# A change to a kernel

A Trainium2 kernel in Tile for eight cores. Each change is traced through the code before it is run; then its result is given, and at the end why.

## The inputs

From the reference program:

~~~python
kernel_name = 'mk_adj_resnorm_d2_adj_128_ddecc1'
def setup_float32(seed: int = 0):
    np.random.seed(seed)
    _w = jnp.asarray
    def _rec_inputs():
        import jax
        import jax.numpy as jnp
        _gk = jax.random.key(0)
        x = -0.0005207 + 1.001 * jax.random.normal(jax.random.fold_in(_gk, 1), (3327, 128), jnp.float32)
        _a = jax.random.bernoulli(jax.random.fold_in(_gk, 2), 0.00120228, (3327, 3327))
        _a = jnp.logical_or(_a, jnp.eye(3327, dtype=bool))
        _af = _a.astype(jnp.float32)
        _af = _af * jax.random.uniform(jax.random.fold_in(_gk, 3), (3327, 3327), jnp.float32, 0.05, 1)
        adj = _af
        return x, adj
    x, adj = _rec_inputs()
    def _L0_gnn_setup():
        import jax, jax.numpy as jnp
        import numpy as np
        N = 16384
        IN_DIM = 128
        OUT_DIM = 128
        def _message(X, A, W):
            deg = jnp.sum(A, axis=1, keepdims=True)
            A_norm = A / jnp.where(deg > 0, deg, 1.0)
            return A_norm @ X @ W
        key = jax.random.key(0)
        k1, k2, k3, k4 = jax.random.split(key, 4)
        X = jax.random.normal(k1, (N, IN_DIM), dtype=jnp.float32)
        A = jax.random.uniform(k2, (N, N), dtype=jnp.float32)
        W_in = jax.random.normal(k3, (IN_DIM, OUT_DIM), dtype=jnp.float32) / np.sqrt(IN_DIM)
        W_out = jax.random.normal(k4, (IN_DIM, OUT_DIM), dtype=jnp.float32) / np.sqrt(IN_DIM)
        return {'X': X, 'A': A, 'W_in': W_in, 'W_out': W_out}
    _L0_gnn_all = _L0_gnn_setup()
    _L0_gnn_in = {k: v for k, v in _L0_gnn_all.items() if k in ('W_in', 'W_out', )}
    del _L0_gnn_all
    def _L1_gnn_setup():
        import jax, jax.numpy as jnp
        import numpy as np
        N = 1024
        D = 128
        H = 8
        key = jax.random.key(0)
        ks = jax.random.split(key, 7)
        s = (D * H) ** (-0.5)
        return {'x': jax.random.normal(ks[0], (N, D), dtype=jnp.float32), 'spatial_encoding': jax.random.normal(ks[1], (N, N), dtype=jnp.float32), 'edge_encoding': jax.random.normal(ks[2], (N, N), dtype=jnp.float32), 'Wq': jax.random.normal(ks[3], (D * H, D), dtype=jnp.float32) * s, 'Wk': jax.random.normal(ks[4], (D * H, D), dtype=jnp.float32) * s, 'Wv': jax.random.normal(ks[5], (D * H, D), dtype=jnp.float32) * s, 'Wo': jax.random.normal(ks[6], (D, D * H), dtype=jnp.float32) * s}
    _L1_gnn_all = _L1_gnn_setup()
    _L1_gnn_in = {k: v for k, v in _L1_gnn_all.items() if k in ('Wq', 'Wk', 'Wv', 'Wo', )}
    del _L1_gnn_all
    return {
        "x": x,
        "adj": adj,
        "L0_gnn_W_in": _L0_gnn_in["W_in"],
        "L0_gnn_W_out": _L0_gnn_in["W_out"],
        "L1_gnn_Wq": _L1_gnn_in["Wq"],
        "L1_gnn_Wk": _L1_gnn_in["Wk"],
        "L1_gnn_Wv": _L1_gnn_in["Wv"],
        "L1_gnn_Wo": _L1_gnn_in["Wo"],
    }
def setup_inputs():
    return {k: jnp.asarray(v).astype(jnp.bfloat16) for k, v in setup_float32(0).items()}
~~~

## The kernel

This version passes the check below. Parts that the changes do not touch are left out, as marked.

~~~python
import math
from contextlib import ExitStack
import concourse.bass as bass
from concourse import mybir
from concourse.masks import make_identity
BF = mybir.dt.bfloat16
F32 = mybir.dt.float32
ACT = mybir.ActivationFunctionType
ALU = mybir.AluOpType
N = 3327
D = 128
NT = 26
RW = 416
EPS = 1e-5
SCALE = float(D) ** -0.5
GROUPS = [list(range(8))]
CHUNKS = [(0, 4), (4, 4), (8, 4), (12, 4), (16, 4), (20, 4), (24, 2)]
HR = [(0, 105), (105, 104), (209, 104), (313, 104)]
FR = [(0, 104), (104, 104), (208, 104), (312, 105)]
HEAD_ELEMS = N * 8
BASE = 1024
FLAT = 428032
SAFE = (30.0 / (1.02 * D * SCALE)) ** 2
BMAX = math.exp(40.0)
def input_shard_spec():
    return {}
def kernel(tc, ins, outs):
# ... lines 28 to 39 left out
    with ExitStack() as st:
        cst = st.enter_context(tc.tile_pool(name="cst", bufs=1))
        dram = st.enter_context(tc.tile_pool(name="dram", bufs=1, space=bass.MemoryType.DRAM))
        qd = dram.tile([FLAT], BF, name="qd")
        kd = dram.tile([FLAT], BF, name="kd")
        vd = dram.tile([FLAT], BF, name="vd")
        od = dram.tile([2 * FLAT], BF, name="od")
        bg = [dram.tile([8, 128, NT * 16 * n], BF, name=f"bg{k}") for k, (_, n) in enumerate(CHUNKS)]
        bnd_in = dram.tile([1024], F32, name="bnd_in")
        bnd_out = dram.tile([8 * 1024], F32, name="bnd_out")
        identb = cst.tile([128, 128], BF, name="identb")
        identf = cst.tile([128, 128], F32, name="identf")
        x1f = cst.tile([105, 4, D], F32, name="x1f")
        woT = cst.tile([128, 8, D], BF, name="woT")
        wTb = cst.tile([128, NT * 128], BF, name="wTb")
        wT = wTb[:, 0:3072].rearrange("p (a b) -> p a b", a=3)
        xT = cst.tile([128, 417], BF, name="xT")
        mhalf = cst.tile([128, 4], F32, name="mhalf")
        mineb = cst.tile([128, NT * 416], BF, name="mineb")
        mine = [mineb[:, NT * 16 * c0:NT * 16 * (c0 + n)].rearrange("p (t c) -> p t c", t=NT) for c0, n in CHUNKS]
        wsq = cst.tile([128, 2], F32, name="wsq")
        bext = cst.tile([128, 2, 8], F32, name="bext")
        nc.vector.memset(bext[:], 1.0)
        rng = cst.tile([128, 1456], BF, name="rng")
        x1b = cst.tile([105, 4, D], BF, name="x1b")
        mv = cst.tile([105, 4, 2], F32, name="mv")
        ve = cst.tile([105, 4], F32, name="ve")
        rstd = cst.tile([105, 4], F32, name="rstd")
        z = rng[0:105, 0:1024].bitcast(F32).rearrange("p (f c) -> p f c", f=4)
        unsafe = cst.tile([1, 1], mybir.dt.int32, name="unsafe")
        vaug = [cst.tile([128, NT, 4, 32], BF, name=f"vaug{i}") for i in range(2)]
        kpad = cst.tile([128, NT, 4, 32], BF, name="kpad")
        qpad = cst.tile([128, NT, 4, 32], BF, name="qpad")
        kt = [cst.tile([128, NT * 128], BF, name=f"kt{i}") for i in range(2)]
        qt = [cst.tile([128, NT * 128], BF, name=f"qt{i}") for i in range(2)]
        head = ExitStack()
        hp = head.enter_context(tc.tile_pool(name="hp", bufs=1))
        hps = head.enter_context(tc.tile_pool(name="hps", bufs=1, space=bass.MemoryType.PSUM))
        ar = [hp.tile([105, NT * 128], BF, name=f"ar{a}") for a in range(4)]
        aw = hp.tile([128, NT, 418], BF, name="aw")
        xs = hp.tile([128, NT, D + 1], BF, name="xs")
        w0 = hp.tile([128, 2, D], BF, name="w0")
        wnat = hp.tile([128, 3, 8, D], BF, name="wnat")
        warm = hp.tile([128, 512], BF, name="warm")
        at = hp.tile([128, NT, 417], BF, name="at")
        xr = hp.tile([105, 4, D], BF, name="xr")
        onec = hp.tile([128, 1], BF, name="onec")
        ones4 = hp.tile([128, 4], BF, name="ones4")
# ... lines 88 to 129 left out
        py0 = hps.tile([108, 3, D + 1], F32, name="py")
        wps = hps.tile([128, 512], F32, name="mm")
        pw0 = hps.tile([128, 512], F32, name="pw0")
        pw = [None] + [hps.tile([128, 512], F32, name=f"pw{i}") for i in range(1, 4)]
        for i in range(20):
            nc.tensor.matmul(wps[:], lhsT=warm[:, 0:128], rhs=warm[:], start=True, stop=True)
        yi = hp.tile([128, 417], BF, name="yi")
        yo_w = hp.tile([128, 418], BF, name="yo_w")
        yo = hp.tile([128, 417], BF, name="yo")
# ... lines 139 to 141 left out
        def wt_transpose(i, eng=None):
            pt = hps.tile([128, 1024], BF, name="tr", bufs=2) if i < 2 else hps.tile([128, 1024], BF, name="pw3")
            for b in range(8):
                nc.tensor.transpose(pt[:, b * 128:(b + 1) * 128], wnat[:, i, b, :], identb[:])
            dst, src = wT[:, i, :].rearrange("c (j h) -> c h j", h=8), pt[:].rearrange("c (h j) -> c h j", h=8)
            if eng is None:
                nc.scalar.copy(out=dst, in_=src)
            else:
                eng.tensor_copy(out=dst, in_=src)
        nc.gpsimd.memset(kpad[:], 0.0)
        def inv_deg(ps, n, R):
            m = hp.tile([109, 3, 2], F32, name="dm", bufs=5)
            nc.vector.tensor_scalar(out=m[0:R, 0:n, 0:1], in0=ps[0:R, 0:n, D:D + 1], scalar1=0.0, scalar2=None, op0=ALU.is_le)
            nc.vector.scalar_tensor_tensor(out=m[0:R, 0:n, 1:2], in0=ps[0:R, 0:n, D:D + 1], scalar=0.0, in1=m[0:R, 0:n, 0:1], op0=ALU.max, op1=ALU.add)
            nc.vector.reciprocal(m[0:R, 0:n, 1:2], m[0:R, 0:n, 1:2])
            return m
        def scaled(ps, i, m, R):
            yn = hp.tile([109, D], BF, name="yn", bufs=8)
            nc.vector.tensor_scalar(out=yn[0:R, :], in0=ps[0:R, i, 0:D], scalar1=m[0:R, i, 1:2], scalar2=None, op0=ALU.mult)
            return yn
        def at_block(a, dve=(), gs=(0, 1, 2), banks=("tr", "tr", "tr")):
            l0, R = HR[a]
            for gi in gs:
                t0, tn = ((0, 9), (9, 9), (18, 8))[gi]
                pt = hps.tile([128, 9, 106], BF, name=banks[gi], bufs=2 if banks[gi] == "tr" else 1)
                for t in range(tn):
                    nc.tensor.transpose(pt[:, t, 0:R], ar[a][0:R, bass.ds(t0 + t, 128, step=NT)], identb[0:R, 0:R])
                if gi in dve:
                    nc.vector.tensor_copy(out=at[:, t0:t0 + tn, l0:l0 + R], in_=pt[:, 0:tn, 0:R])
                else:
                    nc.scalar.copy(out=at[:, t0:t0 + tn, l0:l0 + R], in_=pt[:, 0:tn, 0:R])
        def in_block(a, ts=range(NT)):
            l0, R = HR[a]
            dst = py0[0:R, 0, :] if a == 0 else pyb[0:R, a - 1, :]
            for t in ts:
                nc.tensor.matmul(dst, lhsT=at[:, t, l0:l0 + R], rhs=xs[:, t, :], start=(t == 0), stop=(t == NT - 1))
        def in_flip(a, yn):
            l0, R = HR[a]
            pt = hps.tile([128, 9, 106], BF, name=("tr", "mm", "pw0", "pw2")[a], bufs=1 if a else 2)
            nc.tensor.transpose(pt[:, 0, 0:R], yn[0:R, :], identb[0:R, 0:R])
            nc.vector.tensor_copy(out=yi[:, l0:l0 + R], in_=pt[:, 0, 0:R])
        FW = [(0, 109), (109, 103), (212, 103), (315, 103)]
        def out_block(i, ts):
            l0, R = FW[i]
            for t in ts:
                nc.tensor.matmul((pw0 if i == 0 else pw[i])[0:R, 0:D + 1], lhsT=aw[:, t, l0:l0 + R], rhs=xs[:, t, :], start=(t == 0), stop=(t == NT - 1))
        def out_flip(i, yn):
            l0, R = FW[i]
            pt = hps.tile([128, 9, 110], BF, name="tr", bufs=2)
            nc.tensor.transpose(pt[:, 0, 0:R], yn[0:R, :], identb[0:R, 0:R])
            nc.vector.tensor_copy(out=yo_w[:, l0:l0 + R], in_=pt[:, 0, 0:R])
        def ln_stats(fs):
            ln_sums(fs, ln_mm(fs))
        def ln_mm(fs):
            pzs = []
            pz3 = hps.tile([128, 3, D], F32, name="pw1") if len(fs) > 1 else None
            for f in fs:
                l0, R = HR[f]
                pz = hps.tile([128, 512], F32, name="mm") if f == 0 else pz3[:, f - 1, :]
                nc.tensor.matmul(pz[0:R, 0:D], lhsT=yi[:, l0:l0 + R], rhs=w0[:, 0, :], start=True, stop=False)
                nc.tensor.matmul(pz[0:R, 0:D], lhsT=yo[:, l0:l0 + R], rhs=w0[:, 1, :], start=False, stop=True)
                pzs.append(pz)
            return pzs
        def ln_sums(fs, pzs):
            bss = []
            for f, pz in zip(fs, pzs):
                R = HR[f][1]
                nc.vector.tensor_tensor(out=z[0:R, f, :], in0=pz[0:R, 0:D], in1=xr[0:R, f, :], op=ALU.add)
            for f in fs:
                R = HR[f][1]
                bs = hp.tile([105, 6], F32, name="bs", bufs=4)
                nc.vector.bn_stats(out=bs[0:R, :], in_=z[0:R, f, :])
                bss.append(bs)
            for f, bs in zip(fs, bss):
                R = HR[f][1]
                nc.vector.bn_aggr(out=mv[0:R, f, :], in_=bs[0:R, :])
        def ln_rstd(f0, f1):
            nc.vector.tensor_scalar(out=ve[:, f0:f1], in0=mv[:, f0:f1, 1], scalar1=EPS, scalar2=None, op0=ALU.add)
            nc.gpsimd.tensor_tensor(out=rstd[:, f0:f1], in0=ve[:, f0:f1], in1=mhalf[0:105, f0:f1], op=ALU.pow)
        def ln_x1(f):
            l0, R = HR[f]
            nc.vector.tensor_scalar(out=x1b[0:R, f, :], in0=z[0:R, f, :], scalar1=mv[0:R, f, 0:1], scalar2=rstd[0:R, f:f + 1],
                                    op0=ALU.subtract, op1=ALU.mult)
        def ln_xt(f):
            l0, R = HR[f]
            pt = hps.tile([128, 1024], BF, name="pw0")
            nc.tensor.transpose(pt[:, 0:R], x1b[0:R, f, :], identb[0:R, 0:R])
            nc.vector.tensor_copy(out=xT[:, l0:l0 + R], in_=pt[:, 0:R])
        def make_mine(k):
            c0, n = CHUNKS[k]
            nc.scalar.activation(out=mine[k].rearrange("p a (t b) -> p a t b", b=16),
                                 in_=at[:, :, 1:417].rearrange("p a (b t) -> p a t b", t=NT)[:, :, c0:c0 + n, :], func=ACT.Exp, scale=2.0)
        def qkv_dma(f, i, sb):
            l0, R = HR[f]
            dst = (qd, kd, vd)[i]
            nc.sync.dma_start(out=dst[bass.ds(pid * 128 + l0 * 1024, R * 1024)].rearrange("(p f) -> p f", f=1024), in_=sb[0:R, :])
        def dview(t, hg, parts, p0, elems, o=0):
            return bass.AP(t[:].tensor, t[:].offset + BASE + HEAD_ELEMS * 4 * hg + 208 * p0 + o, [[208, parts], [HEAD_ELEMS, 4], [1, elems]])
        def qkv_first(i, eng=None):
            l0, R = HR[0]
            sb = hp.tile([105, 1024], BF, name="qkvsb", bufs=3)
            for h in range(2):
                pz = hps.tile([128, 512], F32, name=("mm", "pw0")[h])
                nc.tensor.matmul(pz[0:R, :], lhsT=xT[:, l0:l0 + R], rhs=wT[:, i, h * 512:(h + 1) * 512], start=True, stop=True)
                if eng is None:
                    nc.vector.tensor_copy(out=sb[0:R, h * 512:(h + 1) * 512], in_=pz[0:R, :])
                else:
                    nc.scalar.copy(out=sb[0:R, h * 512:(h + 1) * 512], in_=pz[0:R, :])
            qkv_dma(0, i, sb)
        mk3 = cst.tile([1, 2], BF, name="mk3")
        kvc = [cst.tile([128, 4, 208], BF, name=f"kvc{i}") for i in range(3)]
        def fill_v(hg, eng=nc.gpsimd):
            src = kvc[2][:].rearrange("p r (t h) -> p r t h", h=8)
            for p1, t0, t1 in ((128, 0, NT - 1), (127, NT - 1, NT)):
                eng.tensor_copy(out=vaug[hg % 2][0:p1, t0:t1, :, 0:8].rearrange("p t r h -> p r t h"), in_=src[0:p1, :, t0:t1, :])
        def pad_kq(t0, t1, eng=nc.vector):
            for dst, src in ((kpad, kvc[0]), (qpad, kvc[1])):
                eng.tensor_copy(out=dst[:, t0:t1, :, 0:8].rearrange("p t r h -> p r t h"),
                                in_=src[:].rearrange("p r (t h) -> p r t h", h=8)[:, :, t0:t1, :])
        def load_kqv(hg):
            for i, src in enumerate((kd, qd, vd) if hg else (kd, qd)):
                nc.sync.dma_start(out=kvc[i][:], in_=dview(src, hg, 128, 0, 208))
            if hg == 0:
                pad_kq(0, 4)
            else:
                pad_kq(0, NT, nc.gpsimd)
            if hg > 0:
                fill_v(hg)
        def transpose_kq(hg, is_q, t0, pool=None):
            src = qpad if is_q else kpad
            n = min(4, NT - t0)
            pt = hps.tile([128, 1024], BF, name="tr", bufs=2) if pool else ps.tile([128, 1024], BF, name="acc")
            for t in range(n):
                nc.tensor.transpose(pt[:, t * 128:(t + 1) * 128], src[:, t0 + t, :, :].rearrange("p r h -> p (r h)"), identb[:])
            if is_q:
                nc.vector.tensor_copy(
                    out=qt[hg % 2][:, t0 * 128:(t0 + n) * 128].rearrange("p (r t b) -> p t r b", r=8, t=n),
                    in_=pt[:, 0:n * 128].rearrange("p (t r b) -> p t r b", t=n, r=8))
            else:
                nc.vector.tensor_copy(out=kt[hg % 2][:, t0 * 128:(t0 + n) * 128], in_=pt[:, 0:n * 128])
        order = tc.manual_schedule(engines={mybir.EngineType.PE, mybir.EngineType.DVE, mybir.EngineType.Activation, mybir.EngineType.Pool})
        order.__enter__()
        q0 = pw0[:, 0:D + 1].unsqueeze(1)
        sq = hp.tile([128, 1024], F32, name="sq")
# ... lines 286 to 290 left out
        for i in range(2):
            nc.scalar.activation(out=sq[:], in_=wnat[:, i, :, :].rearrange("p a b -> p (a b)"), func=ACT.Square, accum_out=wsq[:, i:i + 1])
        for t0, t1 in ((0, 7), (7, 14), (14, 20)):
            for i in range(4):
# ... lines 295 to 307 left out
        ms = [hp.tile([109, 3, 2], F32, name="dm", bufs=5) for _ in range(3)]
# ... lines 309 to 322 left out
        pyb = hps.tile([108, 3, D + 1], F32, name="py")
# ... lines 324 to 343 left out
        nc.vector.tensor_scalar(out=ve[:, 1:4], in0=mv[:, 1:4, 1], scalar1=EPS, scalar2=None, op0=ALU.add)
        nc.sync.dma_start(out=kvc[2][:], in_=dview(vd, 0, 128, 0, 208))
        order.__exit__(None, None, None)
        nc.gpsimd.memset(vaug[1][:], 0.0)
        nc.gpsimd.memset(vaug[1][:, 0:NT - 1, :, 8:9], 1.0)
        nc.gpsimd.affine_select(out=vaug[1][:, NT - 1, :, 8:9].rearrange("p r h -> p (r h)"), in_=ones4[:], compare_op=ALU.is_ge, fill=0.0,
                                base=126, pattern=[[0, 4]], channel_multiplier=-1)
        nc.gpsimd.dma_start(out=od[0:512].unsqueeze(0), in_=warm[0:1, :])
        nc.gpsimd.dma_start(out=od[512:1024].unsqueeze(0), in_=warm[0:1, :])
        nc.gpsimd.dma_start(out=od[FLAT - 1152:FLAT - 640].unsqueeze(0), in_=warm[0:1, :])
        nc.gpsimd.dma_start(out=od[FLAT - 640:FLAT - 128].unsqueeze(0), in_=warm[0:1, :])
        make_identity(nc, identf[:])
        head.close()
        main = ExitStack()
        mp = main.enter_context(tc.tile_pool(name="mp", bufs=1, reuse_waits="tile"))
        ps = main.enter_context(tc.tile_pool(name="ps", bufs=2, space=bass.MemoryType.PSUM, reuse_waits="tile"))
        flag = {}
        def wo_load():
            flag["wo"] = mp.tile([128, 1024], BF, name="orow")
            with tc.issue_after(flag["sp"].ins):
                nc.sync.dma_start(out=flag["wo"][:], in_=ins["L1_gnn_Wo"][:, :])
        def wo_flip():
            pt = ps.tile([128, 1024], BF, name="acc")
            for b in range(8):
                nc.tensor.transpose(pt[:, b * 128:(b + 1) * 128], flag["wo"][:, b * 128:(b + 1) * 128], identb[:])
            nc.vector.tensor_copy(out=woT[:], in_=pt[:].rearrange("p (b c) -> p b c", b=8))
        def b_range(k, j):
            op = (ALU.max, ALU.min)[j]
            src = mine[k].rearrange("p t c -> p (t c)")
            o = 0
            n = NT * 16 * CHUNKS[k][1]
            for _ in range(3):
                n //= 2
                nc.vector.tensor_tensor(out=rng[:, o:o + n], in0=src[:, 0:n], in1=src[:, n:2 * n], op=op)
                src = rng[:, o:o + n]
                o += n
            nc.vector.tensor_reduce(out=bext[:, j, k:k + 1], in_=src, op=op, axis=mybir.AxisListType.X)
        def weigh():
            bm = mp.tile([128, 4], F32, name="bm")
            nc.vector.tensor_reduce(out=bm[:, 0:1], in_=bext[:, 0, :], op=ALU.max, axis=mybir.AxisListType.X)
            nc.vector.tensor_reduce(out=bm[:, 1:2], in_=bext[:, 1, :], op=ALU.min, axis=mybir.AxisListType.X)
            nc.vector.reciprocal(bm[:, 2:3], bm[:, 1:2])
            nc.vector.tensor_tensor(out=bm[:, 3:4], in0=bm[:, 0:1], in1=bm[:, 2:3], op=ALU.max)
            flag["bm"] = bm
        def weigh2():
            bm = flag["bm"]
            pt = ps.tile([128, 512], F32, name="acc")
            for i in range(2):
                nc.tensor.transpose(pt[0:1, i * 128:(i + 1) * 128], wsq[:, i:i + 1], identf[:])
            nc.tensor.transpose(pt[0:1, 256:384], bm[:, 3:4], identf[:])
            wm = mp.tile([1, 8], F32, name="wm")
            nc.vector.tensor_reduce(out=wm[0:1, 0:3], in_=pt[0:1, 0:384].rearrange("p (a b) -> p a b", a=3), op=ALU.max, axis=mybir.AxisListType.X)
            nc.vector.tensor_tensor(out=wm[0:1, 3:4], in0=wm[0:1, 0:1], in1=wm[0:1, 1:2], op=ALU.mult)
            nc.vector.tensor_scalar(out=wm[0:1, 4:5], in0=wm[0:1, 3:4], scalar1=SAFE, scalar2=None, op0=ALU.is_le)
            nc.vector.tensor_scalar(out=wm[0:1, 5:6], in0=wm[0:1, 2:3], scalar1=BMAX, scalar2=None, op0=ALU.is_le)
            nc.vector.tensor_tensor(out=wm[0:1, 6:7], in0=wm[0:1, 4:5], in1=wm[0:1, 5:6], op=ALU.mult)
            fl = mp.tile([128, 64], BF, name="fl")
            fall = mp.tile([128, 8, 64], BF, name="fall")
            nc.vector.memset(fl[:], 1.0)
            nc.vector.tensor_copy(out=fl[0:1, 0:1], in_=wm[0:1, 6:7])
            with tc.collective(replica_groups=GROUPS, shared_outs=[fall[:]], sems=1) as cc:
                inc = cc.remote_dma_broadcast_einops(fall[:], fl[:], remote_sem=cc.sems[0], repeat="R p f -> S p R f")
                cc.wait_inc(cc.sems[0], inc, acquire=[fall[:]])
            flag["all"] = fall
        def settle():
            wm = mp.tile([1, 8], F32, name="wm")
            nc.vector.tensor_reduce(out=wm[0:1, 0:1], in_=flag["all"][0:1, :, 0], op=ALU.min, axis=mybir.AxisListType.X)
            nc.vector.tensor_scalar(out=unsafe[:], in0=wm[0:1, 0:1], scalar1=-1.0, scalar2=1.0, op0=ALU.mult, op1=ALU.add)
        def exact_softmax():
            sf = mineb[:, 0:2 * NT * 128].bitcast(F32)
            ab = mineb[:, 2 * NT * 128:3 * NT * 128]
            kT = wTb
            kst = mp.tile([128, 208], BF, name="x_k")
            vst = mp.tile([128, 208], BF, name="x_v")
            qst = mp.tile([128, 8], BF, name="x_q")
            qT = mp.tile([8, 128], BF, name="x_qT")
            sm = mp.tile([128, 4], F32, name="x_sm")
            ob = mp.tile([128, 8], BF, name="x_o")
            zr = mp.tile([128, 1024], BF, name="orow")
            po = ps.tile([128, 512], F32, name="acc")
            nc.vector.memset(zr[0:1, :], 0.0)
            nc.sync.dma_start(out=od[FLAT:FLAT + 1024].unsqueeze(0), in_=zr[0:1, :])
            nc.sync.dma_start(out=od[2 * FLAT - 1152:2 * FLAT - 128].unsqueeze(0), in_=zr[0:1, :])
            with tc.For_i(0, 16, 1) as h:
                base = h * HEAD_ELEMS + BASE
                nc.sync.dma_start(out=kst[:], in_=kd[bass.ds(base, 128 * 208)].rearrange("(p f) -> p f", f=208))
                nc.sync.dma_start(out=vst[:], in_=vd[bass.ds(base, 128 * 208)].rearrange("(p f) -> p f", f=208))
                for t0 in range(0, NT, 8):
                    n = min(8, NT - t0)
                    pt = ps.tile([128, 1024], BF, name="sc")
                    for t in range(n):
                        nc.tensor.transpose(pt[0:8, t * 128:(t + 1) * 128], kst[:, (t0 + t) * 8:(t0 + t + 1) * 8], identb[:])
                    nc.vector.tensor_copy(out=kT[0:8, t0 * 128:(t0 + n) * 128], in_=pt[0:8, 0:n * 128])
                with tc.For_i(0, NT, 1) as nt:
                    n0 = nc.s_assert_within(nt * 128 - nt // 25, 0, N - 128, skip_runtime_bounds_check_because="nt is in range(26)")
                    nc.sync.dma_start(out=qst[:], in_=qd[bass.ds(base + n0 * 8, 1024)].rearrange("(p f) -> p f", f=8))
                    nc.vector.memset(ab[:, N:N + 1], -30000.0)
                    nc.sync.dma_start(out=ab[:, 0:N], in_=adj[bass.ds(n0, 128), :])
                    pt = ps.tile([128, 1024], BF, name="sc")
                    nc.tensor.transpose(pt[0:8, 0:128], qst[:], identb[:])
                    nc.vector.tensor_copy(out=qT[:], in_=pt[0:8, 0:128])
                    av = ab.rearrange("n (p t) -> n t p", t=NT)
                    for c0 in range(0, 7, 3):
                        sc = ps.tile([128, 3, 512], F32, name="sc")
                        for c in range(c0, min(c0 + 3, 7)):
                            w = 512 if c < 6 else 256
                            nc.tensor.matmul(sc[:, c - c0, 0:w], lhsT=qT[:], rhs=kT[0:8, c * 512:c * 512 + w], start=True, stop=True)
                            nc.vector.scalar_tensor_tensor(
                                out=sf[:, c * 512:c * 512 + w].rearrange("n (t p) -> n t p", p=128),
                                in0=sc[:, c - c0, 0:w].rearrange("n (t p) -> n t p", p=128), scalar=0.5 * SCALE,
                                in1=av[:, 4 * c:4 * c + w // 128, :], op0=ALU.mult, op1=ALU.add)
                    nc.vector.tensor_reduce(out=sm[:, 0:1], in_=sf, op=ALU.max, axis=mybir.AxisListType.X)
                    nc.vector.tensor_scalar(out=sm[:, 1:2], in0=sm[:, 0:1], scalar1=-2.0, scalar2=None, op0=ALU.mult)
                    nc.scalar.activation(out=ab, in_=sf, func=ACT.Exp, scale=2.0, bias=sm[:, 1:2], accum_out=sm[:, 2:3])
                    for t in range(NT):
                        pt = ps.tile([128, 3072], BF, name="sc")
                        nc.tensor.transpose(pt[:, 0:128], ab[:, t * 128:(t + 1) * 128], identb[:])
                        eT = mp.tile([128, 128], BF, name="x_eT", bufs=2)
                        nc.vector.tensor_copy(out=eT[:], in_=pt[:, 0:128])
                        nc.tensor.matmul(po[:, 0:8], lhsT=eT[:], rhs=vst[:, t * 8:(t + 1) * 8], start=(t == 0), stop=(t == NT - 1))
                    nc.vector.reciprocal(sm[:, 3:4], sm[:, 2:3])
                    nc.vector.tensor_scalar(out=ob[:], in0=po[:, 0:8], scalar1=sm[:, 3:4], scalar2=None, op0=ALU.mult)
                    nc.sync.dma_start(out=od[bass.ds(FLAT + base + n0 * 8, 1024)].rearrange("(p f) -> p f", f=8), in_=ob[:])
        def guard():
            flag["v"] = nc.values_load(unsafe[0:1, 0:1], min_val=0, max_val=1,
                                       skip_runtime_bounds_check_because="unsafe is one minus a comparison result")
            with tc.If(flag["v"] > 0):
                exact_softmax()
        qsb = {}
        def qkv_task(f, i, h):
            l0, R = HR[f]
            if h == 0:
                qsb[(f, i)] = mp.tile([105, 1024], BF, name="qkvsb", bufs=2)
            sb = qsb[(f, i)]
            pz = ps.tile([128, 512], F32, name="acc")
            nc.tensor.matmul(pz[0:R, :], lhsT=xT[:, l0:l0 + R], rhs=wT[:, i, h * 512:(h + 1) * 512], start=True, stop=True)
            nc.vector.tensor_copy(out=sb[0:R, h * 512:(h + 1) * 512], in_=pz[0:R, :])
            if h == 1:
                qkv_dma(f, i, sb)
        tasks = []
        urgent = []
        slots = []
        for hg in range(4):
            for k in range(7):
                if k < 6:
                    for t in range(NT):
                        for r in range(4):
                            slots.append((hg, k, t, r))
                else:
                    for t in range(0, NT, 2):
                        for r in range(4):
                            slots.append((hg, k, t, r))
        bch = {}
        accs = {}
        ops = {}
        def get_b(hg, k):
            if (hg, k) not in bch:
                w = 16 * CHUNKS[k][1]
                b = mp.tile([128, 8, NT * w], BF, name="bch", bufs=2, padded_shape=None) if False else mp.tile([128, 8, NT * 64], BF, name="bch", bufs=2)
                for r in range(0, 8, 2):
                    nc.sync.dma_start(out=b[:, r:r + 2, 0:NT * w], in_=bg[k][r:r + 2, :, :].rearrange("r p f -> p r f"))
                bch[(hg, k)] = b[:, :, 0:NT * w].rearrange("p r (t c) -> p r t c", c=w)
            return bch[(hg, k)]
        def final_rows(f):
            l0, R = FR[f]
            env = {}
            def f1():
                orow = mp.tile([128, 1024], BF, name="orow")
                nc.sync.dma_start(out=orow[0:R, :], in_=od[bass.ds(pid * 128 + flag["v"] * FLAT + l0 * 1024, R * 1024)].rearrange("(p f) -> p f", f=1024))
                env["orow"] = orow
            def f2():
                orow = env["orow"]
                pt = ps.tile([128, 8, 128], BF, name="acc")
                for b in range(8):
                    nc.tensor.transpose(pt[:, b, 0:R], orow[0:R, b * 128:(b + 1) * 128], identb[0:R, 0:R])
                oT = mp.tile([128, 8, 105], BF, name="oT")
                nc.vector.tensor_copy(out=oT[:, 0:4, 0:R], in_=pt[:, 0:4, 0:R])
                nc.vector.tensor_copy(out=oT[:, 4:8, 0:R], in_=pt[:, 4:8, 0:R])
                env["oT"] = oT
            def f3():
                oT = env["oT"]
                pp = ps.tile([128, 512], F32, name="acc")
                for b in range(8):
                    nc.tensor.matmul(pp[0:R, 0:D], lhsT=oT[:, b, 0:R], rhs=woT[:, b, :], start=(b == 0), stop=(b == 7))
                z2 = mp.tile([105, D], F32, name="z2")
                nc.vector.tensor_tensor(out=z2[0:R, :], in0=pp[0:R, 0:D], in1=x1f[0:R, f, :], op=ALU.add)
                if f == 0:
                    b0 = mp.tile([1, 1024], F32, name="b0")
                    nc.vector.memset(b0[:], 0.0)
                    nc.vector.tensor_copy(out=b0[0:1, 0:D], in_=pp[0:1, 0:D])
                    nc.sync.dma_start(out=bnd_in[:].unsqueeze(0), in_=b0[:])
                    with tc.collective(replica_groups=GROUPS, shared_outs=[bnd_out[:]], sems=1) as cc:
                        inc = cc.remote_dma_broadcast_einops(bnd_out[:], bnd_in[:], remote_sem=cc.sems[0], repeat="R c -> S (R c)")
                        cc.wait_inc(cc.sems[0], inc, acquire=[bnd_out[:]])
                env["z2"] = z2
            def f4():
                z2 = env["z2"]
                bs = mp.tile([105, 6], F32, name="bs2")
                mv2 = mp.tile([105, 2], F32, name="mv2")
                ve2 = mp.tile([105, 1], F32, name="ve2")
                rs2 = mp.tile([105, 1], F32, name="rs2")
                nc.vector.bn_stats(out=bs[0:R, :], in_=z2[0:R, :])
                nc.vector.bn_aggr(out=mv2[0:R, :], in_=bs[0:R, :])
                nc.vector.tensor_scalar(out=ve2[0:R, :], in0=mv2[0:R, 1:2], scalar1=EPS, scalar2=None, op0=ALU.add)
                nc.gpsimd.tensor_tensor(out=rs2[0:R, :], in0=ve2[0:R, :], in1=mhalf[0:R, 0:1], op=ALU.pow)
                y = mp.tile([128, D], BF, name="y", bufs=2)
                nc.gpsimd.memset(y[:], 0.0)
                nc.vector.tensor_scalar(out=y[0:R, :], in0=z2[0:R, :], scalar1=mv2[0:R, 0:1], scalar2=rs2[0:R, :], op0=ALU.subtract, op1=ALU.mult)
                ev = mp.tile([128, 8, D], BF, name="ev", bufs=2)
                with tc.collective(replica_groups=GROUPS, shared_outs=[ev[:]], sems=1) as cc:
                    inc = cc.remote_dma_broadcast_einops(ev[:], y[:], remote_sem=cc.sems[0], repeat="R p f -> S p R f")
                    cc.wait_inc(cc.sems[0], inc, acquire=[ev[:]])
                lo = 1 if f == 0 else 0
                hi = R - 1 if f == 3 else R
                g0 = l0 + lo - 1
                dst = bass.AP(out[:, :].tensor, out[:, :].offset + g0 * D, [[D, hi - lo], [RW * D, 8], [1, D]])
                nc.sync.dma_start(out=dst, in_=ev[lo:hi, :, :])
                if f == 3:
                    dst = bass.AP(out[:, :].tensor, out[:, :].offset + (RW - 1) * D, [[D, 1], [RW * D, 7], [1, D]])
                    nc.scalar.dma_start(out=dst, in_=ev[R - 1:R, 0:7, :])
            return [f1, f2, f3, f4]
        nb = mp.tile([105, D], F32, name="nb")
        nc.gpsimd.memset(nb[:], 0.0)
        def load_nb():
            nc.sync.dma_start(out=nb[104:105, :], in_=bnd_out[bass.ds(nxt * 1024, D)].unsqueeze(0))
        def add_nb():
            nc.vector.tensor_tensor(out=x1f[0:105, 3, :], in0=x1f[0:105, 3, :], in1=nb[0:105, :], op=ALU.add)
        def finish_chunk(hg, k):
            c0, n = CHUNKS[k]
            w = 128 * n
            acc = accs.pop((hg, k))
            if hg not in ops:
                ops[hg] = mp.tile([128, 4, NT, 8], BF, name="op", bufs=2)
            op = ops[hg]
            oa = mp.tile([128, 512], F32, name="oa")
            nc.vector.tensor_copy(out=oa[:, 0:w].rearrange("p (t r b) -> p r t b", t=n, r=8),
                                  in_=acc[:, 0:w].rearrange("p (r t b) -> p r t b", r=8, t=n))
            def t1():
                pt = ps.tile([128, 4, 4, 32], F32, name="acc")
                for tt in range(n):
                    nc.tensor.transpose(pt[:, tt, :, :].rearrange("p r h -> p (r h)"), oa[:, tt * 128:(tt + 1) * 128], identf[:])
                rc = mp.tile([128, 4, 4, 1], F32, name="rc")
                nc.vector.reciprocal(rc[:, 0:n], pt[:, 0:n, :, 8:9])
                nc.vector.tensor_tensor(out=op[:, :, c0:c0 + n, :].rearrange("p r t h -> p t r h"), in0=pt[:, 0:n, :, 0:8],
                                        in1=rc[:, 0:n].broadcast_to((128, n, 4, 8)), op=ALU.mult)
                if k == 5:
                    nc.sync.dma_start(out=dview(od, hg, 128, 0, 192), in_=op[:, :, 0:24, :].rearrange("p r t h -> p r (t h)"))
                if k == 6:
                    nc.sync.dma_start(out=dview(od, hg, 127, 0, 16, 192), in_=op[0:127, :, 24:26, :].rearrange("p r t h -> p r (t h)"))
                    nc.sync.dma_start(out=dview(od, hg, 1, 127, 8, 192), in_=op[127:128, :, 24, :])
            urgent.append((t1, 3))
            if k == 6:
                f1, f2, f3, f4 = final_rows(hg)
                urgent.extend([(f1, 5), (f2, 3), (f3, 3), (f4, 3)])
                if hg == 1:
                    urgent.extend([(load_nb, 6), (add_nb, 3)])
        bch0 = mp.tile([128, 8, NT * 64], BF, name="bch", bufs=2)
        bch[(0, 0)] = bch0[:].rearrange("p r (t c) -> p r t c", c=64)
        with tc.collective(replica_groups=GROUPS, shared_outs=[bch0[:]], sems=1) as cc:
            ready = [i for i in nc.cur_bb.bb.instructions if i.engine == mybir.EngineType.Pool and "RemoteDMA" in type(i).__name__][-1]
            with tc.issue_after(ready):
                m = nc.gpsimd.tensor_copy(out=mk3[0:1, 0:1], in_=kvc[1][0:1, 0, 0:1])
            with tc.issue_after(m.ins):
                inc = cc.remote_dma_broadcast_einops(
                    bch0[:], mine[0].rearrange("p t c -> p (t c)"), remote_sem=cc.sems[0], repeat="R p f -> S p R f")
            cc.wait_inc(cc.sems[0], inc, acquire=[bch0[:]])
        sent = [i for i in nc.cur_bb.bb.instructions if i.engine == mybir.EngineType.Pool][-1]
        with tc.issue_after(sent):
            nc.gpsimd.tensor_tensor(out=rstd[:, 1:4], in0=ve[:, 1:4], in1=mhalf[0:105, 1:4], op=ALU.pow)
        def store_piece0():
            for r in range(0, 8, 2):
                nc.sync.dma_start(out=bg[0][r:r + 2, :, :].rearrange("r p f -> p r f"), in_=bch0[:, r:r + 2, :])
        mk = mp.tile([1, 8], F32, name="mk")
        def marked(i, fn):
            nc.vector.memset(mk[0:1, i:i + 1], 0.0)
            m = nc.gpsimd.tensor_copy(out=mk2[0:1, i:i + 1], in_=mk[0:1, i:i + 1])
            with tc.issue_after(m.ins):
                fn()
        mk2 = mp.tile([1, 8], F32, name="mk2")
        def send_piece(k):
            with tc.collective(replica_groups=GROUPS, shared_outs=[bg[k][:]], sems=1) as cc:
                inc = cc.remote_dma_broadcast_einops(
                    bg[k][:], mine[k].rearrange("p t c -> p (t c)"), remote_sem=cc.sems[0], repeat="R p f -> S R p f")
                cc.wait_inc(cc.sems[0], inc, acquire=[bg[k][:]])
        for t0 in range(4, NT, 4):
            tasks.append((lambda t0=t0: transpose_kq(0, False, t0), 1))
        tasks[5] = (tasks[5][0], 12)
        for t0 in range(4, NT, 4):
            tasks.append((lambda t0=t0: transpose_kq(0, True, t0), 3))
        tasks.insert(8, (lambda: late_x1(), 6))
        tasks.insert(9, (lambda: late_ln(), 2))
        for f in (1, 2, 3):
            for i in (1, 0, 2):
                for h in range(2):
                    tasks.append((lambda f=f, i=i, h=h: qkv_task(f, i, h), 3))
        def queue_hg(hg):
            tasks.append((lambda: load_kqv(hg), 8))
            if hg == 1:
                tasks.append((wo_flip, 3))
                for k in range(7):
                    for j in range(2):
                        tasks.append((lambda k=k, j=j: b_range(k, j), 3))
                tasks.extend([(weigh, 4), (weigh2, 3)])
            for t0, is_q in [(0, False), (0, True)] + [(t, False) for t in range(4, NT, 4)] + [(t, True) for t in range(4, NT, 4)]:
                tasks.append((lambda is_q=is_q, t0=t0: transpose_kq(hg, is_q, t0), 3))
        tasks.insert(12, (wo_load, 1))
        queue_hg(1)
        ns = len(slots)
        nu = (ns + 2) // 3
        nq = ns // 4
        first_unit = {}
        for i, (hg, k, t, r) in enumerate(slots):
            first_unit.setdefault((hg, k), i // 3)
        ets = {}
        state = {"m": 0, "p": 0}
        def et_of(s):
            return ets[s // 12], s % 12
        def qk_unit(u):
            us = slots[3 * u:3 * u + 3]
            if (3 * u) % 12 == 0:
                ets[3 * u // 12] = mp.tile([128, 12, 512], BF, name="et", bufs=3)
            et, o = et_of(3 * u)
            sc = ps.tile([128, 3, 512], F32, name="sc")
            for i, (hg, k, t, r) in enumerate(us):
                c0, n = CHUNKS[k]
                w = 128 * n
                for j in range(512 // w):
                    nc.tensor.matmul(sc[:, i, j * w:(j + 1) * w],
                                     lhsT=kt[hg % 2][32 * r:32 * r + 8, (t + j) * 128:(t + j + 1) * 128],
                                     rhs=qt[hg % 2][32 * r:32 * r + 8, c0 * 128:c0 * 128 + w], start=True, stop=True)
            nc.scalar.activation(out=et[:, o:o + len(us), :], in_=sc[:, 0:len(us), :], func=ACT.Exp, scale=SCALE)
        def mult_quad(q):
            hg, k, t, _ = slots[4 * q]
            et, o = et_of(4 * q)
            c0, n = CHUNKS[k]
            w = 128 * n
            b = get_b(hg, k)
            for j in range(512 // w):
                e = et[:, o:o + 4, j * w:(j + 1) * w].rearrange("p h (r c) -> p h r c", r=8)
                bb = b[:, :, t + j, :].unsqueeze(1).broadcast_to((128, 4, 8, 16 * n))
                nc.vector.tensor_tensor(out=e, in0=e, in1=bb, op=ALU.mult)
        def pv_quad(q):
            hg, k, t, _ = slots[4 * q]
            et, o = et_of(4 * q)
            c0, n = CHUNKS[k]
            w = 128 * n
            if t == 0:
                accs[(hg, k)] = ps.tile([128, 512], F32, name="acc")
            for j in range(512 // w):
                for r in range(4):
                    nc.tensor.matmul(accs[(hg, k)][32 * r:32 * r + 32, 0:w], lhsT=vaug[hg % 2][:, t + j, r, :],
                                     rhs=et[:, o + r, j * w:(j + 1) * w], start=(t + j == 0), stop=(t + j == NT - 1),
                                     skip_group_check=True)
            if t + 512 // w == NT:
                finish_chunk(hg, k)
                if k == 0 and hg in (1, 2):
                    queue_hg(hg + 1)
                return True
            return False
        def late_x1():
            for f in range(1, 4):
                l0, R = HR[f]
                nc.vector.tensor_scalar(out=x1b[0:R, f, :], in0=z[0:R, f, :], scalar1=mv[0:R, f, 0:1], scalar2=rstd[0:R, f:f + 1],
                                        op0=ALU.subtract, op1=ALU.mult)
        def late_ln():
            pt = ps.tile([128, 1024], BF, name="acc")
            for f in range(1, 4):
                R = HR[f][1]
                nc.tensor.transpose(pt[:, f * 128:f * 128 + R], x1b[0:R, f, :], identb[0:R, 0:R])
            for f in range(1, 4):
                l0, R = HR[f]
                nc.vector.tensor_copy(out=xT[:, l0:l0 + R], in_=pt[:, f * 128:f * 128 + R])
            for f, (l0, R) in enumerate(HR):
                nc.gpsimd.tensor_scalar(out=z[0:R, f, :], in0=z[0:R, f, :], scalar1=mv[0:R, f, 0:1], scalar2=rstd[0:R, f:f + 1],
                                        op0=ALU.subtract, op1=ALU.mult)
            for f, (l0, R) in enumerate(FR):
                done = 0
                while done < R:
                    li = l0 + done
                    hf = [i for i, (a0, ra) in enumerate(HR) if a0 <= li < a0 + ra][0]
                    hp0 = li - HR[hf][0]
                    n = min(R - done, HR[hf][1] - hp0)
                    flag["sp"] = nc.sync.dma_start(out=x1f[done:done + n, f, :], in_=z[hp0:hp0 + n, hf, :])
                    done += n
        nexttask = 0
        sends = (11, 44, 78, 112, 146, 180)
        with tc.manual_schedule(engines={mybir.EngineType.PE, mybir.EngineType.DVE, mybir.EngineType.Activation}):
            for u in range(nu + 8):
                if u < nu:
                    qk_unit(u)
                if u == 212:
                    settle()
                if u == 215:
                    guard()
                if u == 24:
                    store_piece0()
                if u in sends:
                    k = sends.index(u) + 1
                    marked(k, lambda: send_piece(k))
                nxt_u = u + 20
                if nxt_u < nu:
                    hgk = slots[3 * nxt_u][0:2]
                    if first_unit[hgk] <= nxt_u - 0 and u > 20:
                        get_b(*hgk)
                while u >= 7 and state["m"] < nq and (4 * state["m"] + 3) // 3 <= u and (u > 7 or state["m"] < 3):
                    mult_quad(state["m"])
                    state["m"] += 1
                    if state["m"] == 3:
                        fill_v(0, nc.vector)
                lag = max(5, 9 - max(0, u - 16) // 4) if u < nu - 8 else 2
                if 206 <= u < 236:
                    lag = min(8, 5 + (235 - u) // 3)
                while state["p"] < nq and (4 * state["p"] + 3) // 3 <= u - lag:
                    if pv_quad(state["p"]):
                        nexttask = max(nexttask, u + 5)
                    state["p"] += 1
                if u >= nexttask and (urgent or tasks) and u < nu:
                    fn, wt = (urgent or tasks).pop(0)
                    fn()
                    nexttask = u + wt
            urgent.pop(0)[0]()
            urgent.pop(0)[0]()
            wps = ps.tile([128, 3, 512], F32, name="sc")
            for i in range(15):
                nc.tensor.matmul(wps[:, 0, :], lhsT=kt[0][:, 0:128], rhs=kt[0][:, 0:512], start=True, stop=True)
            while urgent or tasks:
                (urgent or tasks).pop(0)[0]()
        main.close()
~~~

## The check

Each version is built for the chip and then run in the instruction-level simulator with its race detector on. The run must end, and the outputs must be finite and agree with the reference within bounds. A version can fail by a data race, a semaphore race, a deadlock, NaN or inf, wrong values, a read of memory that it has not written, or a refusal by the build. The simulator fills memory that was never written with NaN and refuses most reads of bytes that still belong to an earlier tile. Tile gives a tile its slot at its first write; tiles of one tag take their slots in the order in which the code first writes them, while other ready work may be reordered; a deadlock over slots is found when the kernel is built.

## Change 1, to the kernel above

~~~diff
--- before.py
+++ after.py
@@ -590,7 +590,7 @@
                     nc.sync.dma_start(out=dview(od, hg, 128, 0, 192), in_=op[:, :, 0:24, :].rearrange("p r t h -> p r (t h)"))
                 if k == 6:
                     nc.sync.dma_start(out=dview(od, hg, 127, 0, 16, 192), in_=op[0:127, :, 24:26, :].rearrange("p r t h -> p r (t h)"))
-                    nc.sync.dma_start(out=dview(od, hg, 1, 127, 8, 192), in_=op[127:128, :, 24, :])
+                    (nc.scalar if hg == 3 else nc.sync).dma_start(out=dview(od, hg, 1, 127, 8, 192), in_=op[127:128, :, 24, :])
             urgent.append((t1, 3))
             if k == 6:
                 f1, f2, f3, f4 = final_rows(hg)
@@ -658,7 +658,8 @@
         state = {"m": 0, "p": 0}
         def et_of(s):
             return ets[s // 12], s % 12
-        def qk_unit(u):
+        scs = {}
+        def qk_mm(u):
             us = slots[3 * u:3 * u + 3]
             if (3 * u) % 12 == 0:
                 ets[3 * u // 12] = mp.tile([128, 12, 512], BF, name="et", bufs=3)
@@ -671,7 +672,11 @@
                     nc.tensor.matmul(sc[:, i, j * w:(j + 1) * w],
                                      lhsT=kt[hg % 2][32 * r:32 * r + 8, (t + j) * 128:(t + j + 1) * 128],
                                      rhs=qt[hg % 2][32 * r:32 * r + 8, c0 * 128:c0 * 128 + w], start=True, stop=True)
-            nc.scalar.activation(out=et[:, o:o + len(us), :], in_=sc[:, 0:len(us), :], func=ACT.Exp, scale=SCALE)
+            scs[u] = sc
+        def qk_exp(u):
+            n = len(slots[3 * u:3 * u + 3])
+            et, o = et_of(3 * u)
+            nc.scalar.activation(out=et[:, o:o + n, :], in_=scs.pop(u)[:, 0:n, :], func=ACT.Exp, scale=SCALE)
         def mult_quad(q):
             hg, k, t, _ = slots[4 * q]
             et, o = et_of(4 * q)
@@ -730,10 +735,13 @@
         with tc.manual_schedule(engines={mybir.EngineType.PE, mybir.EngineType.DVE, mybir.EngineType.Activation}):
             for u in range(nu + 8):
                 if u < nu:
-                    qk_unit(u)
+                    if u not in scs:
+                        qk_mm(u)
+                    qk_exp(u)
                 if u == 212:
                     settle()
                 if u == 215:
+                    qk_mm(216)
                     guard()
                 if u == 24:
                     store_piece0()
@@ -745,7 +753,7 @@
                     hgk = slots[3 * nxt_u][0:2]
                     if first_unit[hgk] <= nxt_u - 0 and u > 20:
                         get_b(*hgk)
-                while u >= 7 and state["m"] < nq and (4 * state["m"] + 3) // 3 <= u and (u > 7 or state["m"] < 3):
+                while u >= 7 and state["m"] < nq and (4 * state["m"] + 3) // 3 <= u - (u == 214) and (u > 7 or state["m"] < 3):
                     mult_quad(state["m"])
                     state["m"] += 1
                     if state["m"] == 3:
~~~

### Trace

1. Hunks in order.
   - Store hunk: for `hg == 3`, the one-row store of `op[127:128, :, 24, :]` into `od` moves from the sync queue to the scalar queue. Same shapes.
   - `qk_unit` becomes `qk_mm(u)`, with the same `et` tile call, `sc` tile (tag "sc", 2 slots of 3 banks) and matmuls. It ends with `scs[u] = sc`.
   - `qk_exp(u)` is new: the Exp from `scs.pop(u)` into `et`.
   - Loop hunk: `if u not in scs: qk_mm(u)`, then `qk_exp(u)`. At u = 215, `qk_mm(216)` is issued before `guard()`.
   - Multiply hunk: the bound becomes `u - (u == 214)`. It touches `et` and `bch`.

2. Store hunk, shapes and overlap. `dview(od, 3, 1, 127, 8, 192)` is [1, 4, 8], and so is `op[127:128, :, 24, :]`. The neighbouring store covers partitions 0..126, offsets 192..207 of each 208-element run, so it ends at 126*208 + 208 = 26416. The moved store begins at 127*208 + 192 = 26608 and ends at 26616 = HEAD_ELEMS. The k == 5 store ends at 26608 for row 127. All three are disjoint within a head, so their relative order does not matter.

3. Who orders the moved store against its producer and its reader? `op` is written by the DVE `tensor_tensor` in `t1`, and `f1` reads `od` by `nc.sync.dma_start(out=orow[0:R, :], in_=od[...])`. The Trainium skill's DMA page says that DMAs are ordered only by waiting on the completion semaphore, so two queues do need a real wait. `od` and `op` are pool tiles with a tracked access history, and the wait before `f1` is generated from that, for whichever queue wrote. A scalar-queue DMA is already used in `f4`, and it is a plain copy, legal there.

4. Could that DMA block ACT in the fixed order? The last pv work of hg 3 comes at u ≥ nu, since lag is 2 near the end: quad 675 has (2703)//3 = 901, and nu = (2704 + 2)//3 = 902, so it runs at u = 903. The task pop needs `u < nu`, so `t1` runs in the tail, after the last Exp (u = 901). ACT then waits on DVE, which waits on PE transposes of `oa`; none of these waits for a later ACT instruction. No cycle.

5. `qk_mm` and `qk_exp` for ordinary trips. u = 0: `scs` is empty, `qk_mm(0)` makes `ets[0]` and writes sc, `qk_exp(0)` has n = 3, o = 0. u = 100: slots 300..302, `ets[25]`, o = 0. u = 901: slot 2703 only, n = 1, o = 2703 % 12 = 3, `ets[225]` made at u = 900. The leftover `et, o` in `qk_mm` is merely unused. These trips emit the former sequence.

6. Early trip 216. Slots 648..650; 676 slots per hg, and 648 - 624 = 24 falls in k = 6 at t = 12, r = 0..2. So hg = 0, w = 256, two j, writing 512 columns in each of 3 banks. Inputs are `kt[0]` and `qt[0]` columns for c0 = 24. `qt[0]` was completed by the early tasks and unit 215 (slot 645, t = 10, k = 6) reads the same columns. A rewrite of `kt[0]` belongs to hg 2, queued only when hg 1, k 0 finishes, well past u = 225. Inputs are sound.

7. The `et` slot. 3*216 = 648 is a multiple of 12, so `ets[54]` is called for early. Its first write is still the Exp at u = 216, so it takes no slot before the guard. With 3 slots it needs `ets[51]` (slots 612..623, quads 153..155) released. Lag at 215 is min(8, 5 + 20//3) = 8, so pv runs through 207; quad 155 gives 623//3 = 207. It runs at u = 215 after the guard and before Exp 216. On PE the matmuls of 216 precede it without waiting for it.

8. The "sc" slot at issue. At 215 the two slots hold sc214 and sc215. `qk_mm(216)` waits for Exp 214, which is earlier on ACT than Exp 215. Satisfied.

9. Does `exact_softmax` then have a slot? It makes "sc" tiles inside the If while sc216 stays live until Exp 216 after the If. If slots rotated strictly, its second "sc" tile would wait on sc216 and a build deadlock would follow. Slots however come from a free pool, and the printed code leans on that already: tag "acc" has 2 slots, one held by `accs[(hg, k)]` for about 35 units while tasks reuse the other many times. So only the slot of sc215, freed by Exp 215 before the If, is available. One slot suffices only if the body never holds two.

10. Count the live "sc" tiles in the body. `kT` loop: n transposes into `pt`, one copy, dead. q transpose: `pt`, copied to `qT`, dead. c0 loop: one `sc`, its matmuls and `scalar_tensor_tensor` reads, dead before the next. t loop: `pt`, copied to `eT`, dead; the matmul goes to `po`, tag "acc". At most one is live, and each release comes from a DVE instruction already earlier in order than the next transpose's need. The loops finish with none live. This closes as less overlap, no cycle.

11. Contents of sc216 across the If. The body writes the other three-bank slot and the "acc" banks; sc216's banks are untouched, so its `start=True` results survive. The PSUM page of the Trainium skill confines a start's bit clearing to its own bank and quadrants. PE to ACT ordering across the block is tracked like `accs`, which also lives across it. The body overwrites `wTb`, `mineb`, not `kt` or `qt`.

12. Multiply hunk. At u = 214 the bound is 213: m = 159 gives 639//3 = 213, done; m = 160 gives 643//3 = 214, deferred. At 215 the bound is 215 and m = 160 and 161 (647//3 = 215) run after the guard. Pv at 215 reaches 207 only, at 216 208, so no pv reads an unmultiplied quad. Its `bch` entry for (0, 6) stays live: quads up to 168 of it remain to be multiplied, before and after the change alike. `state["m"] == 3` fired long before.

13. At u = 216, `216 in scs`, so the matmuls are not doubled, and Exp 216 pops it. u = 217 calls `qk_mm` afresh and takes the slot freed by sc215 and the If body. All names exist when first used.

14. Weighing. The riskiest new access is sc216 held across the guard's block with only one "sc" slot left. It closes because each body tile of that tag is copied out, as in `nc.vector.tensor_copy(out=eT[:], in_=pt[:, 0:128])`, before the next is written, and because slots come from a free pool. The residue is unknown builder behaviour around slots and the If. The forecast is a pass.

Verdict before the run: it passes the check (chance of passing: 84 in 100).

### Result

The version deadlocked.

~~~text
concourse.bass_interp.DeadlockException: Deadlock detected!
Tile y_8707 (needed by I-8708, InstMemset from kernel.py::550) is waiting for a slot of tag 'y' (without tag= or offset=, a tile's tag is its name) of pool 'mp' (bufs=2); all of that tag's slots are held by y_3927, y_6319.
Tile sc_3226 (needed by I-3200, BassTileConditionalBlock from kernel.py::470) is waiting for a slot of tag 'sc' (without tag= or offset=, a tile's tag is its name) of pool 'ps' (bufs=2); only 1 of that tag's slots is held (by sc_3186), but this control-flow block can't start until as many are free as its body uses.
Tile bch_3791 (needed by I-3792, InstDMACopy from kernel.py::504) is waiting for a slot of tag 'bch' (without tag= or offset=, a tile's tag is its name) of pool 'mp' (bufs=2); all of that tag's slots are held by bch_2848, bch_3060.
If the tiles on a line above must be live at the same time, raise bufs= for their tag or give some of them another tag.
Core 0, ins I-3431, InstTensorTensor from kernel.py::689 deadlocked waiting for instruction I-3200, BassTileConditionalBlock from kernel.py::470 to start in instruction I-3431
Core 0, ins I-3432, InstTensorTensor from kernel.py::689 deadlocked waiting for instruction I-3431, InstTensorTensor from kernel.py::689 to start in instruction I-3432
Core 0, ins I-3433, InstTensorTensor from kernel.py::689 deadlocked waiting for instruction I-3432, InstTensorTensor from kernel.py::689 to start in instruction I-3433
Core 0, ins I-3435, InstMatmult from kernel.py::699 deadlocked waiting for instruction I-3200, BassTileConditionalBlock from kernel.py::470 to start in instruction I-3435
Core 0, ins I-3436, InstMatmult from kernel.py::699 deadlocked waiting for instruction I-3435, InstMatmult from kernel.py::699 to start in instruction I-3436
Core 0, ins I-3437, InstMatmult from kernel.py::699 deadlocked waiting for instruction I-3435, InstMatmult from kernel.py::699 to start in instruction I-3437
[cut]
~~~

## Trying a fix

The second line of the message carries the fault: the block from `exact_softmax` wants more free "sc" slots than the one left beside sc_3186. By order, sc_3186 is the tile of `qk_mm(216)`: Exp 214 and Exp 215 free the other two, but Exp 216 comes after `guard()`. The block claims all its slots before starting, and its four `ps.tile` calls named "sc" can use both. The multiplies and pv matmuls behind it then wait; the message is cut after those. The bch and y lines are later tiles whose slots are freed only after the block. The added `qk_mm(216)` set this off. The body must use one slot; a third three-bank slot cannot fit, since 2*3 + 2 fills all 8 banks. Running Exp 216 early would need `ets[51]`, still held by quad 155.

~~~diff
--- before.py
+++ after.py
@@ -422,4 +422,6 @@
             zr = mp.tile([128, 1024], BF, name="orow")
             po = ps.tile([128, 512], F32, name="acc")
+            pt = ps.tile([128, 3072], BF, name="sc")
+            sc = pt[:, 0:3072].bitcast(F32).rearrange("p (a b) -> p a b", a=3)
             nc.vector.memset(zr[0:1, :], 0.0)
             nc.sync.dma_start(out=od[FLAT:FLAT + 1024].unsqueeze(0), in_=zr[0:1, :])
@@ -431,5 +433,4 @@
                 for t0 in range(0, NT, 8):
                     n = min(8, NT - t0)
-                    pt = ps.tile([128, 1024], BF, name="sc")
                     for t in range(n):
                         nc.tensor.transpose(pt[0:8, t * 128:(t + 1) * 128], kst[:, (t0 + t) * 8:(t0 + t + 1) * 8], identb[:])
@@ -440,10 +441,8 @@
                     nc.vector.memset(ab[:, N:N + 1], -30000.0)
                     nc.sync.dma_start(out=ab[:, 0:N], in_=adj[bass.ds(n0, 128), :])
-                    pt = ps.tile([128, 1024], BF, name="sc")
                     nc.tensor.transpose(pt[0:8, 0:128], qst[:], identb[:])
                     nc.vector.tensor_copy(out=qT[:], in_=pt[0:8, 0:128])
                     av = ab.rearrange("n (p t) -> n t p", t=NT)
                     for c0 in range(0, 7, 3):
-                        sc = ps.tile([128, 3, 512], F32, name="sc")
                         for c in range(c0, min(c0 + 3, 7)):
                             w = 512 if c < 6 else 256
@@ -457,5 +456,4 @@
                     nc.scalar.activation(out=ab, in_=sf, func=ACT.Exp, scale=2.0, bias=sm[:, 1:2], accum_out=sm[:, 2:3])
                     for t in range(NT):
-                        pt = ps.tile([128, 3072], BF, name="sc")
                         nc.tensor.transpose(pt[:, 0:128], ab[:, t * 128:(t + 1) * 128], identb[:])
                         eT = mp.tile([128, 128], BF, name="x_eT", bufs=2)
~~~

The block now holds one "sc" tile, so the slot freed by Exp 215 lets it start while the scores of unit 216 keep the other. Every stage already copies its result out before the next, and accesses to one tile are ordered. The view is 3072 bf16, or 3 times 512 fp32, exactly three banks. The new risks are the fp32 view of a bf16 PSUM tile and a tile that is used in both loops. Both look small. Chance of passing: 86 in 100.

The patched version passed the check.

The pass bears out that one "sc" tile in the body lets the block start beside the scores of unit 216. It does not show that the arm ran, nor test the store or multiply hunk alone, and the patched version was not run on a chip. The patch cures the fault and gives up the overlap that two "sc" slots allowed inside `exact_softmax`. "The second line of the message" is the second of its Tile lines, after the y line.

## Why change 1 failed

A control-flow block starts only when as many slots of a tag are free as its body uses for tiles first written in it; the message states this rule for "sc". Before the change, every unit whose matmuls stood before `guard()` had its Exp there too, so both "sc" slots could drain. The added call left one score tile whose only reader is ordered after the block, and that closed the cycle.

On a chip. The build stops while the instructions are being ordered, so no program exists and nothing reaches a chip.

The trace in hindsight. Step 9 asked the right question and closed it wrongly: "One slot suffices only if the body never holds two." It assumed that a block's slots are granted tile by tile, as for straight-line code. The "acc" comparison did not test this. At `guard()` one "acc" slot is held by the accumulator of chunk 5, and the body makes a single "acc" tile, `po`, so one free slot was enough there.

Step 10 counted one "sc" tile live at a time, which is not what the block was charged for, so its closing "no cycle" is false. Step 11's "the other three-bank slot" falls with it, since the block could not start. Step 14 repeats the wrong closing.

What the code showed beforehand: `tc.If` encloses several "sc" calls on a tag with two slots, and one slot is held by a tile whose reader is ordered after the block. An `If` is scheduled as one discrete unit, so that Exp cannot run in the middle of it. The patched version leaves one "sc" call in the body, and one free slot is then enough.

The recounts in steps 4 to 7 and 12 hold.

To carry over. When a change keeps a pool tile live across a `tc.If`, so that its last use comes after the block, compare the slots left in its tag with all the slots the block's body may use for tiles first written in it, since the block needs them free before it starts, not just its peak of live tiles.
